# Causal gated multi-head attention with output projection, then a feed-forward block

A Trainium2 kernel in raw Bass, and a series of changes to it. Each change is traced through the code, then its result is given.

The kernel runs attention, `ffn_up` and `ffn_down`, and each engine has its own instruction stream ordered by cumulative semaphores. Attention is a software pipeline over heads: one segment attends head `main`, turns the queries and keys of `turned`, projects `projected` and loads the weights of `w`, with two buffer slots for alternate heads. The row maximum of each query is written, negated, into row `R_SHIFT` of `q_ext`, so that the score matmul subtracts it before the exponential. fp32 products are formed from high and low float32r parts. The two feed-forward stages walk eight blocks of 512 tokens, with the first and last block peeled from the loop.

## The inputs

The reference program's inputs, by name, type and shape:

~~~text
L0_attn_x: float32 [2, 2048, 256]
L0_attn_Wq: float32 [256, 1024]
L0_attn_Wk: float32 [256, 1024]
L0_attn_Wv: float32 [256, 1024]
L0_attn_Wproj: float32 [1024, 256]
L0_attn_q_rms_w: float32 [64]
L0_attn_k_rms_w: float32 [64]
L0_attn_omega: float32 [16]
L0_attn_u: float32 [16, 64]
L0_ffn_w1_w: float32 [1024, 256]
L0_ffn_w1_s: float32 [1024]
L0_ffn_w2_w: float32 [1024, 256]
L0_ffn_w2_s: float32 [1024]
L0_ffn_h1_w: float32 [1024, 1024]
L0_ffn_h1_s: float32 [1024]
L0_ffn_h2_w: float32 [1024, 1024]
L0_ffn_h2_s: float32 [1024]
L0_ffn_w3_w: float32 [256, 1024]
L0_ffn_w3_s: float32 [256]
~~~

## The kernel

This version passes the check below. Parts that the changes do not touch are left out, as marked.

~~~python
import concourse.bass as bass
from concourse import mybir
from contextlib import ExitStack
F32 = mybir.dt.float32
F32R = mybir.dt.float32r
ACT = mybir.ActivationFunctionType
ALU = mybir.AluOpType
AX = mybir.AxisListType
B, T, C = 2, 2048, 256
H, D = 16, 64
HID = 1024
P = 128
TT = T // P
KC = C // P
QB = 512
NQB = T // QB
TQ = QB // P
NEG = -1.0e30
EPS_RMS, EPS_U, EPS_LN = 1e-5, 1e-6, 1e-5
CQ, CK, CG, CV = 0, D, 2 * D, 2 * D + 1
WCOLS = 3 * D + 2
ONE = WCOLS - 1
R_BIAS, R_SHIFT = D, 96
UNITS = [(qb, kt) for qb in range(NQB) for kt in range(TQ * (qb + 1))]
MAXES = [(qt, kc) for qt in range(TT) for kc in range(qt // TQ + 1)]
NU, NM = len(UNITS), len(MAXES)
LAG = 2
LEAD = 5
PR = 4
NPJ = TT // 2
NTR = 2 * NQB + NQB
NYM = 3
NXT = TT // 2
PAIRS = H // 2
OUTS = NQB * NYM
SOFTPLUS_PARTS = 7
GATE_PARTS = SOFTPLUS_PARTS + 2
GATE = 23
IDENT_MADE = 2
GP_CONSTANTS = 20 + H + 2
BEFORE = 2 * NU
def group_end(qb):
    return sum(1 for qt, _ in MAXES if qt // TQ <= qb)
def segment_steps(main, turned, projected, more, odd, new_x):
    extra = []
    if turned:
# ... lines 47 to 94 left out
def attention(nc, x, wq, wk, wv, wproj, q_rms_w, k_rms_w, omega, u, sum_dram):
    ctx = ExitStack()
    with ctx:
        def sb(name, shape, dt=F32):
            return ctx.enter_context(nc.sbuf_tensor(name, shape, dt))
        def pb(name):
            return ctx.enter_context(nc.psum_tensor(name, [P, 512], F32))
        def sem(name):
            return ctx.enter_context(nc.semaphore(name))
# ... lines 104 to 122 left out
        k_ext = [sb(f"k_ext{i}", [P, T], F32R) for i in range(2)]
        q_ext = [sb(f"q_ext{i}", [P, T], F32R) for i in range(2)]
        q_max = [sb(f"q_max{i}", [P, T], F32R) for i in range(2)]
        bias = [sb(f"bias{i}", [P, TT, NQB]) for i in range(2)]
        away = sb("away", [P, TT, NQB])
        key_no = sb("key_no", [P, TT])
        exps = sb("exps", [P, PR, QB])
        y_tok = sb("y_tok", [P, TT, P])
        yt_hi = sb("yt_hi", [P, QB], F32R)
        yt_lo = sb("yt_lo", [P, QB], F32R)
        wp_in = sb("wp_in", [P, C])
        wp_hi = sb("wp_hi", [P, C], F32R)
        wp_lo = sb("wp_lo", [P, C], F32R)
        sumsq = sb("sumsq", [P, 2, TT])
        mean_sq = sb("mean_sq", [P, 2, TT])
        rs = sb("rs", [P, 2, TT])
        power = sb("power", [P, 2 * TT])
        g = sb("g", [P, 10, TT])
        c_hi = sb("c_hi", [P, TT], F32R)
        jc_hi = sb("jc_hi", [P, TT], F32R)
        maxes = sb("maxes", [P, TT, NQB])
        neg_max = sb("neg_max", [P, TT], F32R)
        recip = sb("recip", [P, TQ])
        omega_eff = sb("omega_eff", [P, H])
        slopes = sb("slopes", [P, H])
        u_gate = sb("u_gate", [P, H, D])
        u_norm = sb("u_norm", [P, 2, H])
        half = sb("half", [P, H])
        one = sb("one", [P, KC])
        qk_w = sb("qk_w", [P, D])
        rms_in = sb("rms_in", [P, 2, D])
        ps_s = [pb(f"ps_s{i}") for i in range(2)]
        ps_m = [pb(f"ps_m{i}") for i in range(2)]
        ps_v = pb("ps_v")
        ps_p = pb("ps_p")
        ps_t = pb("ps_t")
        ps_y = pb("ps_y")
        s_par = sem("s_par")
# ... lines 161 to 180 left out
        rs_done = sem("rs_done")
        nrm = sem("nrm")
        gate = sem("gate")
        gate_e = sem("gate_e")
        tok_done = sem("tok_done")
        tr_full = sem("tr_full")
        tr_free = sem("tr_free")
        qk_hi = sem("qk_hi")
        dup = [[sem(f"dup{i}{qb}") for qb in range(NQB)] for i in range(2)]
        mx_full = sem("mx_full")
        mx_free = sem("mx_free")
        nm_done = sem("nm_done")
        st_full = sem("st_full")
        ex_done = sem("ex_done")
        pv_done = sem("pv_done")
        rc_done = sem("rc_done")
        y_done = sem("y_done")
        ym_full = sem("ym_full")
        ym_free = sem("ym_free")
        yt_done = sem("yt_done")
        sum_out = sem("sum_out")
        def first_bank(j):
            return (ps_y, ps_v)[j % 2]
        class Segment:
            def __init__(self, main, turned, projected, h_projected, w, h_w, slot, pair=-1, hp=0, ym=0, yt=0, ym_last=0, new_x=False, batch=0):
                self.main, self.turned, self.projected, self.h_projected = main, turned, projected, h_projected
                self.w, self.h_w, self.slot, self.other = w, h_w, slot, 1 - slot
                self.pair, self.hp, self.ym, self.yt, self.ym_last, self.new_x = pair, hp, ym, yt, ym_last, new_x
                self.batch = batch
                self.steps = segment_steps(main is not None, turned is not None, projected is not None,
                                           w is not None, slot == 1, new_x)
            def attended(self, ahead):
                return (self.turned, self.other, self.pair + self.slot) if ahead else (self.main, self.slot, self.pair)
        def over_heads(eng, begin, segment, end):
            begin()
            segment(Segment(None, None, 0, 0, 1, 1, 1))
            segment(Segment(None, 0, 1, 1, 2, 2, 1))
            def pair_of(first, hp, batch):
                g = 2 * (first + hp)
                ym = NXT * (batch + 1) + OUTS * (first + hp)
                yt = NXT * (batch + 1) + NQB * (first + hp)
                h = 2 * hp
                segment(Segment(g, g + 1, g + 2, h + 2, g + 3, h + 3, 0, first + hp, hp, ym, yt, ym, batch=batch))
                return g, h, ym, yt
            for batch in range(B):
                first = batch * PAIRS
                for hp in range(PAIRS - 2):
                    g, h, ym, yt = pair_of(first, hp, batch)
                    segment(Segment(g + 1, g + 2, g + 3, h + 3, g + 4, h + 4, 1, first + hp, hp, ym, yt, ym, batch=batch))
                hp = PAIRS - 2
                g, h, ym, yt = pair_of(first, hp, batch)
                more = batch + 1 < B
                segment(Segment(g + 1, g + 2, g + 3, h + 3, g + 4 if more else None, 0, 1, first + hp, hp, ym, yt, ym, batch=batch))
                hp = PAIRS - 1
                g, ym, yt = g + 2, ym + OUTS, yt + NQB
                if more:
                    segment(Segment(g, g + 1, g + 2, 0, g + 3, 1, 0, first + hp, hp, ym + NXT, yt + NXT, ym, new_x=True, batch=batch))
                    segment(Segment(g + 1, g + 2, g + 3, 1, g + 4, 2, 1, first + hp, hp, ym + NXT, yt + NXT, ym, batch=batch))
                else:
                    segment(Segment(g, g + 1, None, 0, None, 0, 0, first + hp, hp, ym, yt, ym, batch=batch))
                    segment(Segment(g + 1, None, None, 0, None, 0, 1, first + hp, hp, ym, yt, ym, batch=batch))
                end(batch)
        block = ctx.enter_context(nc.Block())
        @block.sync
        def _(sp):
            for w, src in ((rms_in[:, 0, :], q_rms_w), (rms_in[:, 1, :], k_rms_w), (omega_eff[:], omega),
                           (u_gate[:].rearrange("p h d -> p (h d)"), u.rearrange("h d -> (h d)"))):
                sp.dma_start(w, src.partition_broadcast(P)).then_inc(s_par, 16)
            def load_weights(n, h):
                sp.wait_ge(w_done, 1 + 2 * n)
                for dst, src in ((CQ, wq), (CK, wk), (CV, wv)):
                    sp.dma_start(w_in[:, :, dst:dst + D],
                                 src[:, bass.ds(h * D, D)].rearrange("(k p) d -> p k d", p=P)).then_inc(w_load, 16)
# ... lines 254 to 258 left out
            def load_acc(batch):
                sp.dma_start(acc[:], x[batch * T:(batch + 1) * T, :].rearrange("(t p) c -> p t c", p=P)).then_inc(x_in, 16)
# ... lines 261 to 265 left out
            def segment(sg):
                if sg.main is not None and sg.slot == 0:
                    sp.wait_ge(wp_done, 1 + 2 * sg.pair)
                    sp.dma_start(wp_in[:], wproj[bass.ds(sg.hp * P, P), :]).then_inc(wp_load, 16)
                if sg.new_x:
                    for j in range(NXT):
                        load_x_rows(1, sg.ym - NXT, j)
                for qc in range(NQB):
                    if sg.turned is not None:
                        n, s = sg.turned, sg.other
                        cols = slice(qc * QB, (qc + 1) * QB)
                        sp.wait_ge(qk_hi, 1 + 2 * NQB * n + 2 * qc + 1)
                        sp.dma_start(k_split[s][0:D, cols].bitcast(F32), k_ext[s][0:D, cols].bitcast(F32)).then_inc(dup[s][qc], 16)
                        sp.wait_ge(qk_hi, 1 + 2 * NQB * n + 2 * qc + 2)
                        sp.dma_start(q_twice[s][0:D, cols].bitcast(F32), q_max[s][0:D, cols].bitcast(F32)).then_inc(dup[s][qc], 16)
                        sp.dma_start(q_twice[s][D:P, cols].bitcast(F32), q_max[s][0:D, cols].bitcast(F32)).then_inc(dup[s][qc], 16)
                if sg.w is not None:
                    load_weights(sg.w, sg.h_w)
            def end(batch):
                for qb in range(NQB):
                    sp.wait_ge(ym_free, 1 + NXT * B + OUTS * PAIRS * (batch + 1) - NYM * (NQB - 1 - qb))
                    sp.dma_start(sum_dram[batch * T + qb * QB:batch * T + (qb + 1) * QB, :].rearrange("(t p) c -> p t c", p=P),
                                 acc[:, qb * TQ:(qb + 1) * TQ, :]).then_inc(sum_out, 16)
                sp.wait_ge(sum_out, 16 * NQB * (batch + 1))
                if batch + 1 < B:
                    load_acc(batch + 1)
            over_heads(sp, begin, segment, end)
        @block.gpsimd
        def _(gp):
            made = [0]
            def link(ins):
# ... lines 297 to 300 left out
            gp.sem_inc(wp_done, 1)
            link(nc.gpsimd.memset(ident[:], 0.0))
            link(nc.gpsimd.affine_select(out=ident[:], in_=ident[:], compare_op=ALU.not_equal, fill=1.0, base=0,
                                        pattern=[[-1, P]], channel_multiplier=1))
            assert made[0] == IDENT_MADE
# ... lines 306 to 337 left out
            def split_weights(n):
                gp.wait_ge(w_load, 48 * (n + 1))
                gp.wait_ge(wg_done, n + 2)
                gp.wait_ge(pj_full, 1 + NPJ * n)
                nc.gpsimd.tensor_tensor(w_hi[:], w_in[:], one[:].unsqueeze(2).broadcast_to([P, KC, WCOLS]), ALU.mult).then_inc(w_done, 1)
                gp.wait_ge(w_done, 1 + 2 * n + 1)
                nc.gpsimd.tensor_tensor(w_lo[:], w_in[:], w_hi[:].bitcast(F32), ALU.subtract).then_inc(w_done, 1)
            def begin():
                split_weights(0)
            def segment(sg):
                for step in sg.steps:
                    if step[0] == "weights":
                        split_weights(sg.w)
                    if step[0] == "values in":
# ... lines 352 to 354 left out
                        nc.gpsimd.tensor_tensor(values[sg.other][:, :, 0:D], raw[:, :, CV:CV + D],
                                                one[:, 0:1].unsqueeze(2).broadcast_to([P, TT, D]), ALU.mult).then_inc(v_in, 1)
                    if step[0] == "square":
                        n = sg.projected
                        gp.wait_ge(pj_free, 1 + NPJ * (n + 1))
                        if sg.turned is not None:
                            gp.wait_ge(tr_free, 1 + NTR * sg.turned + 2 * NQB)
                        nc.gpsimd.tensor_tensor(k_tok[:, :, 0:D], raw[:, :, CK:CK + D], raw[:, :, CK:CK + D], ALU.mult)
                        nc.gpsimd.tensor_tensor(q_tok[:, :, 0:D], raw[:, :, CQ:CQ + D], raw[:, :, CQ:CQ + D], ALU.mult).then_inc(sq_done, 1)
# ... lines 364 to 369 left out
                    if step[0] == "output weights":
                        gp.wait_ge(wp_load, 16 * (sg.pair + 1))
                        gp.wait_ge(ym_full, 1 + sg.ym_last)
                        nc.gpsimd.tensor_tensor(wp_hi[:], wp_in[:], one[:, 0:1].broadcast_to([P, C]), ALU.mult).then_inc(wp_done, 1)
                        gp.wait_ge(wp_done, 1 + 2 * sg.pair + 1)
                        nc.gpsimd.tensor_tensor(wp_lo[:], wp_in[:], wp_hi[:].bitcast(F32), ALU.subtract).then_inc(wp_done, 1)
            over_heads(gp, begin, segment, lambda batch: None)
        @block.scalar
        def _(act):
# ... lines 379 to 392 left out
            def segment(sg):
                for step in sg.steps:
# ... lines 395 to 417 left out
                    if step[0] == "turn":
                        m, i = sg.turned, step[1]
                        cols = slice((i // 2) * QB, (i // 2 + 1) * QB)
                        dst = (k_ext, q_max)[i % 2][sg.other]
                        act.wait_ge(tr_full, 1 + NTR * m + i + 1)
                        nc.scalar.activation(dst[:, cols], ps_t[:], ACT.Copy).then_inc(qk_hi, 1)
                    if step[0] == "out" and step[2] == 0:
                        qb = step[1]
# ... lines 426 to 429 left out
        def _(dve):
# ... lines 431 to 472 left out
            link(nc.vector.reciprocal(u_norm[:, 1, :], u_norm[:, 0, :]))
            link(nc.vector.tensor_tensor(u_gate[:], u_gate[:], u_norm[:, 1, :].unsqueeze(2).broadcast_to([P, H, D]), ALU.mult))
            link(nc.vector.tensor_scalar(rms_in[:, 1, :], rms_in[:, 1, :], D ** -0.5, None, ALU.mult))
            link(nc.vector.tensor_tensor(u_gate[:], u_gate[:], rms_in[:, 1:2, :].broadcast_to([P, H, D]), ALU.mult))
            link(nc.vector.tensor_tensor(qk_w[:], rms_in[:, 0, :], rms_in[:, 1, :], ALU.mult))
            nc.vector.tensor_copy(ident_r[:], ident[:])
            nc.vector.tensor_copy(mask_kq[:], mask_f[:, 0, :])
            nc.vector.tensor_copy(mask_qk[:], mask_f[:, 1, :])
            rows = y_tok[:].rearrange("p t c -> p (t c)")
            for i in range(2):
                link(nc.vector.tensor_copy(q_ext[i][D:P, :], q_tok[D:P, :, R_BIAS + 4:R_BIAS + 5].broadcast_to([D, TT, P])))
                link(nc.vector.tensor_copy(q_ext[i][D:D + 2, :], rows[D:D + 2, :]))
            nc.vector.memset(mean_sq[:], 1.0).then_inc(s_const, 1)
            dve.sem_inc(wg_done, 1)
            dve.sem_inc(ms_done, 1)
            dve.sem_inc(gate, 1)
            dve.sem_inc(tr_free, 1)
            dve.sem_inc(mx_free, 2)
            dve.sem_inc(nm_done, 1)
            dve.sem_inc(y_done, 1)
            dve.sem_inc(nrm, 1)
            dve.wait_ge(s_const, 1)
            def gate_weights(n, h):
                dve.wait_ge(w_load, 48 * (n + 1))
                dve.wait_ge(wg_done, n + 1)
                nc.vector.tensor_tensor(wg_tmp[:], w_in[:, :, CK:CK + D],
                                        u_gate[:, bass.ds(h, 1), :].broadcast_to([P, KC, D]), ALU.mult).then_inc(wg_t, 1)
                dve.wait_ge(wg_t, n + 1)
                nc.vector.tensor_reduce(w_in[:, :, CG:CG + 1], wg_tmp[:], AX.X, ALU.add).then_inc(wg_done, 1)
            def begin():
                gate_weights(0, 0)
            def segment(sg):
                n, second = sg.main, sg.slot
                m, s = sg.turned, sg.other
                gcount = [0]
                def glink(ins):
# ... lines 509 to 511 left out
                for step in sg.steps:
# ... lines 513 to 554 left out
                    if step[0] == "turn":
                        i = step[1]
                        cols = slice((i // 2) * QB, (i // 2 + 1) * QB)
                        dve.wait_ge(qk_hi, 1 + 2 * NQB * m + i + 1)
                        dst, hi = ((k_split[s][D:P, cols], k_ext[s]), (q_ext[s][0:D, cols], q_max[s]))[i % 2]
                        nc.vector.tensor_tensor(dst, ps_t[0:D, :], hi[0:D, cols].bitcast(F32), ALU.subtract).then_inc(tr_free, 1)
                    if step[0] == "max":
                        v = step[1]
                        qt, kc = MAXES[v]
                        width = min(QB, (qt + 1) * P - kc * QB)
                        dve.wait_ge(mx_full, NM * m + v + 1)
                        if v == 0:
                            dve.wait_ge(nm_done, 1 + NQB * m)
                        nc.vector.tensor_reduce(maxes[:, qt, kc:kc + 1], ps_m[v % 2][:, 0:width], AX.X, ALU.max).then_inc(mx_free, 1)
                    if step[0] == "negmax":
                        qb = step[1]
                        dve.wait_ge(mx_free, 2 + NM * m + group_end(qb))
                        nc.vector.tensor_reduce(neg_max[:, qb * TQ:(qb + 1) * TQ], maxes[:, qb * TQ:(qb + 1) * TQ, 0:qb + 1],
                                                AX.X, ALU.max, negate=True).then_inc(nm_done, 1)
                    if step[0] == "shift":
                        qb = step[1]
                        dve.wait_ge(tr_full, 1 + NTR * m + 2 * NQB + qb + 1)
                        nc.vector.tensor_copy(q_ext[s][R_SHIFT:R_SHIFT + 1, qb * QB:(qb + 1) * QB],
                                              ps_t[R_SHIFT:R_SHIFT + 1, :]).then_inc(tr_free, 1)
                    if step[0] == "divide":
                        qb = step[1]
                        pv = ps_v[:, 0:TQ * (D + 1)].rearrange("p (t c) -> p t c", t=TQ)
                        dve.wait_ge(pv_done, BEFORE + NU * n + len([1 for q, _ in UNITS if q <= qb]))
                        dve.wait_ge(y_done, 1 + NQB * n + qb)
                        nc.vector.reciprocal(recip[:], pv[:, :, D]).then_inc(rc_done, 1)
                        dve.wait_ge(rc_done, NQB * n + qb + 1)
                        nc.vector.tensor_tensor(y_tok[:, qb * TQ:(qb + 1) * TQ, second * D:(second + 1) * D],
                                                pv[:, :, 0:D], recip[:].unsqueeze(2).broadcast_to([P, TQ, D]), ALU.mult).then_inc(y_done, 1)
                    if step[0] == "out":
                        qb, i = step[1], step[2]
                        if i == 0:
                            dve.wait_ge(yt_done, sg.yt + qb + 1)
                            nc.vector.tensor_tensor(yt_lo[:], ps_y[:], yt_hi[:].bitcast(F32), ALU.subtract).then_inc(ym_free, 1)
                        else:
                            t0 = qb * TQ + 2 * (i - 1)
                            if qb == 0 and i == 1:
                                dve.wait_ge(x_in, 16 * (sg.batch + 1))
# ... lines 597 to 601 left out
        def _(pe):
# ... lines 603 to 620 left out
            def split_product(out, pairs):
                terms = [(a, c) for (ah, al), (ch, cl) in pairs for a, c in ((ah, ch), (ah, cl), (al, ch))]
                for i, (a, c) in enumerate(terms):
                    last = nc.tensor.matmul(out, a, c, start=i == 0, stop=i == len(terms) - 1)
                return last
            def segment(sg):
                m, s = sg.turned, sg.other
                for step in sg.steps:
                    if step[0] == "new x":
                        turn_x(step[1], sg.ym - NXT, 1)
                    if step[0] == "scores":
                        u_ = step[1]
                        n, second, pair = sg.attended(step[2])
                        qb, kt = UNITS[u_]
                        diag = kt >= TQ * qb
                        off = max(0, kt - TQ * qb) * P
                        if kt == 0:
                            pe.wait_ge(tr_free, 1 + NTR * n + 2 * NQB + qb + 1)
                            pe.wait_ge(dup[second][qb], 48 * (pair + 1))
                        if u_ == 0:
                            pe.wait_ge(v_in, 1 + n + 1)
                            pe.wait_ge(bias_done, n + 1)
                        pe.wait_ge(ex_done, BEFORE + NU * n + u_ + 1 - 2)
                        out = ps_s[u_ % 2][:, off:QB]
                        q = slice(qb * QB + off, (qb + 1) * QB)
                        k = slice(kt * P, (kt + 1) * P)
                        nc.tensor.matmul(out, k_split[second][:, k], q_twice[second][:, q], start=True, stop=False)
                        last = nc.tensor.matmul(out, k_ext[second][:, k], q_ext[second][:, q], start=False, stop=not diag)
                        if diag:
                            last = nc.tensor.matmul(ps_s[u_ % 2][:, off:off + P], ident_r[:], mask_kq[:], start=False, stop=True)
                        last.then_inc(st_full, 1)
                    if step[0] == "values":
# ... lines 653 to 679 left out
                    if step[0] == "turn":
                        i = step[1]
                        if i == 0:
                            pe.wait_ge(gate, 1 + GATE * (m + 1))
                        pe.wait_ge(tr_free, 1 + NTR * m + i)
                        src = (k_tok, q_tok)[i % 2]
                        for t in range(TQ):
                            last = nc.tensor.transpose(ps_t[:, t * P:(t + 1) * P], src[:, (i // 2) * TQ + t, :], ident[:])
                        last.then_inc(tr_full, 1)
                    if step[0] == "max":
                        v = step[1]
                        qt, kc = MAXES[v]
                        if kc == 0 and qt % TQ == 0:
                            pe.wait_ge(qk_hi, 1 + 2 * NQB * m + 2 * (qt // TQ) + 2)
                        pe.wait_ge(mx_free, 2 + NM * m + v + 1 - 2)
                        width = min(QB, (qt + 1) * P - kc * QB)
                        diag = kc == qt // TQ
                        last = nc.tensor.matmul(ps_m[v % 2][:, 0:width], q_max[s][:, qt * P:(qt + 1) * P],
                                                k_ext[s][:, kc * QB:kc * QB + width], start=True, stop=not diag)
                        if diag:
                            last = nc.tensor.matmul(ps_m[v % 2][:, width - P:width], ident_r[:], mask_qk[:], start=False, stop=True)
                        last.then_inc(mx_full, 1)
                    if step[0] == "shift":
                        qb = step[1]
                        pe.wait_ge(nm_done, 1 + NQB * m + qb + 1)
                        pe.wait_ge(tr_free, 1 + NTR * m + 2 * NQB + qb)
                        for t in range(TQ):
                            col = neg_max[:, qb * TQ + t:qb * TQ + t + 1]
                            last = nc.tensor.matmul(ps_t[:, t * P:(t + 1) * P], col.broadcast_to([P, P]), ident_r[:],
                                                    start=True, stop=True)
                        last.then_inc(tr_full, 1)
                    if step[0] == "out":
                        qb, i = step[1], step[2]
                        pe.wait_ge(ym_free, 1 + sg.ym + NYM * qb + i)
                        if i == 0:
                            pe.wait_ge(y_done, 1 + NQB * sg.main + qb + 1)
                            for t in range(TQ):
                                last = nc.tensor.transpose(ps_y[:, t * P:(t + 1) * P], y_tok[:, qb * TQ + t, :], ident[:])
                        else:
                            if qb == 0:
                                pe.wait_ge(wp_done, 1 + 2 * (sg.pair + 1))
                            for t in range(2):
                                tok = slice((2 * (i - 1) + t) * P, (2 * (i - 1) + t + 1) * P)
                                last = split_product(ps_y[:, t * C:(t + 1) * C], [((yt_hi[:, tok], yt_lo[:, tok]), (wp_hi[:], wp_lo[:]))])
                        last.then_inc(ym_full, 1)
            over_heads(pe, begin, segment, lambda batch: None)
NTOK = 512
NBLK = B * T // NTOK
OC = HID // P
NT = NTOK // P
STAGES = 4
AR = 4
# ... lines 732 to 742 left out
def ffn_up(nc, sum_dram, x1_dram, w1_w, w1_s, w2_w, w2_s, h1_w, h1_s, a_dram):
    ctx = ExitStack()
    with ctx:
        def sb(name, shape, dt=F32):
            return ctx.enter_context(nc.sbuf_tensor(name, shape, dt))
        def pb(name):
            return ctx.enter_context(nc.psum_tensor(name, [P, 512], F32))
        def sem(name):
            return ctx.enter_context(nc.semaphore(name))
# ... lines 752 to 792 left out
        gelu_done = sem("up_gelu_done")
        stored = [sem(f"up_stored{i}") for i in range(AR)]
        table = [(w1_hi, w1_lo, 4 * i, True) for i in range(2)] + [(w2_hi, w2_lo, 4 * i, True) for i in range(2)] \
            + [(h1_hi, h1_lo, i, False) for i in range(OC)]
        rows = [(w, slice(4 * i * P, 4 * (i + 1) * P)) for w in (w1_w, w2_w) for i in range(2)] \
            + [(h1_w, slice(i * P, (i + 1) * P)) for i in range(OC)]
        NW = 2 * len(table)
        FIRST = 8
        assert NW == FIRST + 2 * OC
        def over_blocks(eng, first_x, body):
            first_x(0)
            body(0, True, True)
            for i in range(1, NBLK - 1):
                body(i, True, False)
            body(NBLK - 1, False, False)
        block = ctx.enter_context(nc.Block())
        def load_x(sp, i):
            rows = sum_dram[bass.ds(i * NTOK, NTOK), :].rearrange("(t p) c -> p t c", p=P)
            if not isinstance(i, int) or i > 0:
                sp.wait_ge(x1_out, 16 * i)
            sp.dma_start(x_tok[:], rows).then_inc(x_load, 16)
        def store_x1(sp, i):
            rows = x1_dram[bass.ds(i * NTOK, NTOK), :].rearrange("(t p) c -> p t c", p=P)
            sp.wait_ge(xt_full, 2 * (i + 1))
            sp.dma_start(rows, x_tok[:]).then_inc(x1_out, 16)
# ... lines 818 to 827 left out
        def _(sp):
            load_x(sp, 0)
            for i, s in enumerate((w1_s, w2_s, h1_s)):
                sp.dma_start(scale[:, i, :], s.rearrange("(o p) -> p o", p=P), allow_slow_non_contiguous=True).then_inc(par, 16)
            for i, (w, cut) in enumerate(rows):
                if i >= STAGES:
# ... lines 834 to 836 left out
            over_blocks(sp, lambda i: store_x1(sp, i), sp_body)
            sp.wait_ge(x1_out, 16 * NBLK)
            for s in stored:
                sp.wait_ge(s, 1 + 16 * (OC // AR) * NBLK)
        @block.gpsimd
        def _(gp):
            nc.gpsimd.memset(ident[:], 0.0).then_inc(made, 1)
            gp.wait_ge(made, 1)
            nc.gpsimd.affine_select(out=ident[:], in_=ident[:], compare_op=ALU.not_equal, fill=1.0, base=0,
# ... lines 846 to 851 left out
            def body(i, more, first):
                if more:
                    root(i + 1)
            over_blocks(gp, root, body)
        @block.scalar
        def _(act):
# ... lines 858 to 868 left out
            def turn_x(i):
                for e in range(2):
                    act.wait_ge(xt_full, 2 * i + e + 1)
                    nc.scalar.activation(x_hi[:, :, 2 * e * P:2 * (e + 1) * P],
                                         ps_t[e][:].rearrange("p (k t) -> p k t", k=KC), ACT.Copy).then_inc(xt_hi, 1)
            def body(i, more, first):
                for o in range(OC):
                    if first:
                        weights(FIRST + 2 * o)
                        weights(FIRST + 2 * o + 1)
                    act.wait_ge(l1_full, OC * i + o + 1)
                    if o == 0:
                        act.wait_ge(par, 48)
                    nc.scalar.activation(silu[:, o % 2, :], ps_1[o % 2][:], ACT.Silu, scale=scale[:, 0, o:o + 1]).then_inc(silu_done, 1)
                    act.wait_ge(l1_free, 2 + OC * i + o + 1)
                    nc.scalar.activation(p_hi[:, o, :], prod[:, o % 2, :], ACT.Copy).then_inc(hi_done, 1)
                for o in range(OC):
                    if o == 3 and more:
                        turn_x(i + 1)
                    act.wait_ge(l2_full, OC * i + o + 1)
                    act.wait_ge(stored[o % AR], 1 + 16 * ((OC // AR) * i + o // AR))
                    nc.scalar.activation(gelu[:, o % AR, :], ps_h[o % 2][:], ACT.Gelu, scale=scale[:, 2, o:o + 1]).then_inc(gelu_done, 1)
                if more:
                    nc.scalar.preload_act_table(ACT.Silu)
            over_blocks(act, turn_x, body)
        @block.vector
        def _(dve):
# ... lines 896 to 904 left out
            def normalise_x(i):
# ... lines 906 to 914 left out
                dve.wait_ge(bn_done, 2 * i + 2)
                nc.vector.tensor_scalar(rs[:, 0, :], mean_var[:, :, 1], EPS_LN, None, ALU.add).then_inc(var_done, 1)
                dve.wait_ge(rs_done, i + 1)
                for t in range(NT):
# ... lines 919 to 931 left out
            def body(i, more, first):
                for o in range(OC):
                    if first:
                        weights(FIRST + 2 * o)
                        weights(FIRST + 2 * o + 1)
                    dve.wait_ge(silu_done, OC * i + o + 1)
                    dve.wait_ge(lo_done, 2 + OC * i + o - 1)
                    nc.vector.scalar_tensor_tensor(prod[:, o % 2, :], ps_2[o % 2][:], scale[:, 1, o:o + 1], silu[:, o % 2, :],
                                                   ALU.mult, ALU.mult).then_inc(l1_free, 1)
                    dve.wait_ge(hi_done, OC * i + o + 1)
                    nc.vector.tensor_tensor(p_lo[:, o, :], prod[:, o % 2, :], p_hi[:, o, :].bitcast(F32), ALU.subtract).then_inc(lo_done, 1)
                if more:
                    normalise_x(i + 1)
                    turn_x(i + 1)
# ... lines 946 to 969 left out
            def body(i, more, first):
                for o in range(OC):
                    col = slice(o * P, (o + 1) * P)
                    if o == 0:
                        pe.wait_ge(xt_free, 2 + 2 * (i + 1))
                    if first:
                        weights(FIRST + 2 * o)
                        weights(FIRST + 2 * o + 1)
                    pe.wait_ge(l1_free, 2 + OC * i + o - 1)
                    split_sum(nc, ps_1[o % 2][:], [((w1_hi[:, k, col], w1_lo[:, k, col]), (x_hi[:, k, :], x_lo[:, k, :])) for k in range(KC)])
                    split_sum(nc, ps_2[o % 2][:], [((w2_hi[:, k, col], w2_lo[:, k, col]), (x_hi[:, k, :], x_lo[:, k, :]))
                                                   for k in range(KC)]).then_inc(l1_full, 1)
                if first:
                    pe.wait_ge(wt_free, NW)
                for o in range(OC):
                    col = slice(o * P, (o + 1) * P)
                    if o == 3 and more:
                        turn_x(i + 1)
                    pe.wait_ge(gelu_done, 2 + OC * i + o - 1)
                    for k in range(OC):
                        if o == 0:
                            pe.wait_ge(lo_done, 2 + OC * i + k + 1)
                        for j, (w, p) in enumerate(((h1_hi, p_hi), (h1_lo, p_hi), (h1_hi, p_lo))):
                            last = nc.tensor.matmul(ps_h[o % 2][:], w[:, k, col], p[:, k, :], start=k == 0 and j == 0,
                                                    stop=k == OC - 1 and j == 2)
                    last.then_inc(l2_full, 1)
            over_blocks(pe, turn_x, body)
def ffn_down(nc, a_dram, x1_dram, h2_w, h2_s, w3_w, w3_s, out):
    ctx = ExitStack()
    with ctx:
        def sb(name, shape, dt=F32):
            return ctx.enter_context(nc.sbuf_tensor(name, shape, dt))
        def pb(name):
            return ctx.enter_context(nc.psum_tensor(name, [P, 512], F32))
        def sem(name):
            return ctx.enter_context(nc.semaphore(name))
# ... lines 1006 to 1040 left out
        sum_done = sem("dn_sum_done")
        bn_done = sem("dn_bn_done")
        var_done = sem("dn_var_done")
        rs_done = sem("dn_rs_done")
        ln_done = sem("dn_ln_done")
        out_done = sem("dn_out_done")
        table = [(h2_hi, h2_lo, i, False) for i in range(OC)] + [(w3_hi, w3_lo, i, False) for i in range(KC)]
        rows = [(h2_w, slice(i * P, (i + 1) * P)) for i in range(OC)] + [(w3_w, slice(i * P, (i + 1) * P)) for i in range(KC)]
        NW = 2 * len(table)
        def over_blocks(eng, split_a, body):
            split_a(0)
            body(0, True, True)
            for i in range(1, NBLK - 1):
                body(i, True, False)
            body(NBLK - 1, False, False)
        def weights_at(o):
            return range(2 * (o + 1), NW if o == OC - 1 else 2 * (o + 2))
        block = ctx.enter_context(nc.Block())
        def load_a(sp, i):
            sp.dma_start(a_in[:], a_dram[:, bass.ds(i * NTOK, NTOK)].rearrange("(k p) n -> p k n", p=P)).then_inc(a_load, 16)
        def sp_body(i, more, first):
            sp = nc.sync
            sp.wait_ge(sum_done, 1 + NT * i)
            sp.dma_start(x_tok[:], x1_dram[bass.ds(i * NTOK, NTOK), :].rearrange("(t p) c -> p t c", p=P)).then_inc(x_load, 16)
            if more:
# ... lines 1066 to 1070 left out
        def _(sp):
            sp.dma_start(scale[:], h2_s.rearrange("(o p) -> p o", p=P), allow_slow_non_contiguous=True).then_inc(par, 16)
            sp.dma_start(scale_out[:], w3_s.partition_broadcast(P)).then_inc(par, 16)
            for i, (w, cut) in enumerate(rows):
# ... lines 1075 to 1079 left out
            over_blocks(sp, lambda i: None, sp_body)
            sp.wait_ge(out_done, 1 + 16 * NBLK)
        @block.gpsimd
        def _(gp):
            nc.gpsimd.memset(power[:], -0.5)
            nc.gpsimd.memset(ident[:], 0.0).then_inc(made, 1)
            gp.wait_ge(made, 1)
            nc.gpsimd.affine_select(out=ident[:], in_=ident[:], compare_op=ALU.not_equal, fill=1.0, base=0,
                                    pattern=[[-1, P]], channel_multiplier=1).then_inc(made, 1)
            def body(i, more, first):
                gp.wait_ge(var_done, i + 1)
                nc.gpsimd.tensor_tensor(rs[:, 1, :], rs[:, 0, :], power[:], ALU.pow).then_inc(rs_done, 1)
# ... lines 1092 to 1103 left out
            def split_a(i):
                act.wait_ge(a_load, 16 * (i + 1))
                for k in range(OC):
                    if k == 0:
                        act.wait_ge(l3_full, 1 + OC * i)
                    nc.scalar.activation(a_hi[:, k, :], a_in[:, k, :], ACT.Copy).then_inc(ahi_done, 1)
            def body(i, more, first):
                for o in range(OC):
                    for r in weights_at(o) if first else ():
                        weights(r)
                    act.wait_ge(l3_full, 1 + OC * i + o + 1)
                    act.wait_ge(blo_done, 2 + OC * i + o - 1)
                    nc.scalar.activation(gelu[:, o % 2, :], ps_h[o % 2][:], ACT.Gelu, scale=scale[:, o:o + 1]).then_inc(gelu_done, 1)
                    act.wait_ge(gelu_done, 2 + OC * i + o + 1)
                    if o == 0:
                        act.wait_ge(l4_full, 1 + NT * i)
                    nc.scalar.activation(b_hi[:, o, :], gelu[:, o % 2, :], ACT.Copy).then_inc(bhi_done, 1)
                if more:
                    split_a(i + 1)
            over_blocks(act, split_a, body)
        @block.vector
        def _(dve):
# ... lines 1126 to 1138 left out
            def split_a(i, tiles=range(OC)):
                for k in tiles:
                    dve.wait_ge(ahi_done, OC * i + k + 1)
                    nc.vector.tensor_tensor(a_lo[:, k, :], a_in[:, k, :], a_hi[:, k, :].bitcast(F32), ALU.subtract).then_inc(alo_done, 1)
            def body(i, more, first):
                for o in range(OC):
                    for r in weights_at(o) if first else ():
                        weights(r)
                    dve.wait_ge(bhi_done, OC * i + o + 1)
                    nc.vector.tensor_tensor(b_lo[:, o, :], gelu[:, o % 2, :], b_hi[:, o, :].bitcast(F32), ALU.subtract).then_inc(blo_done, 1)
                if more:
                    split_a(i + 1, range(OC // 4))
                dve.wait_ge(x_load, 16 * (i + 1))
                dve.wait_ge(out_done, 1 + 16 * i)
                for t in range(NT):
                    if more and t > 0:
                        split_a(i + 1, range(t * OC // 4, (t + 1) * OC // 4))
                    dve.wait_ge(l4_full, 1 + NT * i + t + 1)
                    nc.vector.tensor_tensor(y[:, t, :], ps_o[t % 2][:, 0:C], scale_out[:], ALU.mult).then_inc(l4_free, 1)
                    dve.wait_ge(l4_free, 2 + NT * i + t + 1)
                    nc.vector.tensor_tensor(y[:, t, :], y[:, t, :], x_tok[:, t, :], ALU.add).then_inc(sum_done, 1)
                dve.wait_ge(sum_done, 1 + NT * (i + 1))
                for t in range(NT):
                    last = nc.vector.bn_stats(stats[:, t, :], y[:, t, :])
                last.then_inc(bn_done, 1)
                dve.wait_ge(bn_done, 2 * i + 1)
                nc.vector.memset(rs[:, 0, :], 1.0)
                for t in range(NT):
                    last = nc.vector.bn_aggr(mean_var[:, t, :], stats[:, t, :])
                last.then_inc(bn_done, 1)
                dve.wait_ge(bn_done, 2 * i + 2)
                nc.vector.tensor_scalar(rs[:, 0, :], mean_var[:, :, 1], EPS_LN, None, ALU.add).then_inc(var_done, 1)
                dve.wait_ge(rs_done, i + 1)
                for t in range(NT):
                    last = nc.vector.tensor_scalar(y[:, t, :], y[:, t, :], mean_var[:, t, 0:1], rs[:, 1, t:t + 1],
                                                   ALU.subtract, ALU.mult)
                last.then_inc(ln_done, 1)
# ... lines 1176 to 1191 left out
            def body(i, more, first):
                for o in range(OC):
                    col = slice(o * P, (o + 1) * P)
                    if first:
                        for r in weights_at(o):
                            weights(r)
                        pe.wait_ge(wt_free, 2 * (o + 1))
                    pe.wait_ge(gelu_done, 2 + OC * i + o - 1)
                    for k in range(OC):
                        if o == 0:
                            pe.wait_ge(alo_done, 1 + OC * i + k + 1)
                        for j, (w, p) in enumerate(((h2_hi, a_hi), (h2_lo, a_hi), (h2_hi, a_lo))):
                            last = nc.tensor.matmul(ps_h[o % 2][:], w[:, k, col], p[:, k, :], start=k == 0 and j == 0,
                                                    stop=k == OC - 1 and j == 2)
                    last.then_inc(l3_full, 1)
                if first:
                    pe.wait_ge(wt_free, NW)
                for t in range(NT):
                    tok = slice(t * P, (t + 1) * P)
                    pe.wait_ge(l4_free, 2 + NT * i + t - 1)
                    for k in range(OC):
                        if t == 0:
                            pe.wait_ge(blo_done, 2 + OC * i + k + 1)
                        for j, (p, w) in enumerate(((b_hi, w3_hi), (b_hi, w3_lo), (b_lo, w3_hi))):
                            last = nc.tensor.matmul(ps_o[t % 2][:, 0:C], p[:, k, tok], w[:, k, :], start=k == 0 and j == 0,
                                                    stop=k == OC - 1 and j == 2)
                    last.then_inc(l4_full, 1)
            over_blocks(pe, lambda i: None, body)
def program(nc, a, out):
    attended = nc.dram_tensor("attended", (B * T, C), F32, kind="Internal").ap()
    x1 = nc.dram_tensor("x1", (B * T, C), F32, kind="Internal").ap()
    hidden = nc.dram_tensor("hidden", (HID, B * T), F32, kind="Internal").ap()
# ... lines 1224 to 1228 left out
SHAPES = {"L0_attn_x": (B * T, C), "L0_attn_Wq": (C, H * D), "L0_attn_Wk": (C, H * D), "L0_attn_Wv": (C, H * D),
# ... lines 1230 to 1233 left out
def kernel(**inputs):
# ... lines 1235 to 1240 left out
    for name, shape in SHAPES.items():
        a = _np.ascontiguousarray(inputs[name]).reshape(shape)
        arrays[f"in_{name}_dram"] = a
        aps[name] = nc.dram_tensor(f"in_{name}_dram", a.shape, _mybir.dt.from_np(a.dtype), kind="ExternalInput").ap()
    out = nc.dram_tensor("out_0_dram", (B * T, C), _mybir.dt.float32, kind="ExternalOutput").ap()
# ... lines 1246 to 1249 left out
~~~

## The check

Each version is built for the chip and then run in the instruction-level simulator with its race detector on. The run must end, and the outputs must be finite and agree with the reference within bounds. A version can fail by a data race (a PSUM bank conflict among them), a semaphore race, a deadlock, NaN or inf, wrong values, a read of memory that it has not written, or a refusal by the build. The simulator fills memory that was never written with NaN and refuses most reads of bytes that still belong to an earlier tile.

## Change 1, to the kernel above

~~~diff
--- before.py
+++ after.py
@@ -141,7 +141,8 @@
         c_hi = sb("c_hi", [P, TT], F32R)
         jc_hi = sb("jc_hi", [P, TT], F32R)
         maxes = sb("maxes", [P, TT, NQB])
-        neg_max = sb("neg_max", [P, TT], F32R)
+        neg_max = sb("neg_max", [P, TT])
+        shift_rows = sb("shift_rows", [TQ, 2, P], F32R)
         recip = sb("recip", [P, TQ])
         omega_eff = sb("omega_eff", [P, H])
         slopes = sb("slopes", [P, H])
@@ -190,6 +191,8 @@
         mx_full = sem("mx_full")
         mx_free = sem("mx_free")
         nm_done = sem("nm_done")
+        row_made = sem("row_made")
+        row_in = [sem(f"row_in{i}") for i in range(2)]
         st_full = sem("st_full")
         ex_done = sem("ex_done")
         pv_done = sem("pv_done")
@@ -224,7 +227,7 @@
                 return g, h, ym, yt
             for batch in range(B):
                 first = batch * PAIRS
-                for hp in range(PAIRS - 2):
+                with eng.Fori(0, PAIRS - 2) as hp:
                     g, h, ym, yt = pair_of(first, hp, batch)
                     segment(Segment(g + 1, g + 2, g + 3, h + 3, g + 4, h + 4, 1, first + hp, hp, ym, yt, ym, batch=batch))
                 hp = PAIRS - 2
@@ -281,6 +284,11 @@
                         sp.dma_start(q_twice[s][D:P, cols].bitcast(F32), q_max[s][0:D, cols].bitcast(F32)).then_inc(dup[s][qc], 16)
                 if sg.w is not None:
                     load_weights(sg.w, sg.h_w)
+                if sg.turned is not None:
+                    for qb in range(NQB):
+                        sp.wait_ge(row_made, NQB * sg.turned + qb + 1)
+                        sp.dma_start(q_ext[sg.other][R_SHIFT:R_SHIFT + 1, qb * QB:(qb + 1) * QB].bitcast(F32).rearrange("o (t p) -> o t p", t=TQ),
+                                     shift_rows[:, qb % 2, :].bitcast(F32)).then_inc(row_in[qb % 2], 16)
             def end(batch):
                 for qb in range(NQB):
                     sp.wait_ge(ym_free, 1 + NXT * B + OUTS * PAIRS * (batch + 1) - NYM * (NQB - 1 - qb))
@@ -489,6 +497,8 @@
             dve.sem_inc(tr_free, 1)
             dve.sem_inc(mx_free, 2)
             dve.sem_inc(nm_done, 1)
+            for done in row_in:
+                dve.sem_inc(done, 16)
             dve.sem_inc(y_done, 1)
             dve.sem_inc(nrm, 1)
             dve.wait_ge(s_const, 1)
@@ -574,8 +584,10 @@
                     if step[0] == "shift":
                         qb = step[1]
                         dve.wait_ge(tr_full, 1 + NTR * m + 2 * NQB + qb + 1)
-                        nc.vector.tensor_copy(q_ext[s][R_SHIFT:R_SHIFT + 1, qb * QB:(qb + 1) * QB],
-                                              ps_t[R_SHIFT:R_SHIFT + 1, :]).then_inc(tr_free, 1)
+                        dve.wait_ge(row_in[qb % 2], 16 + 16 * (NQB // 2 * m + qb // 2))
+                        nc.vector.tensor_copy(shift_rows[:, qb % 2, :], ps_t[0:TQ, 0:P]).then_inc(row_made, 1)
+                        dve.wait_ge(row_made, NQB * m + qb + 1)
+                        dve.sem_inc(tr_free, 1)
                     if step[0] == "divide":
                         qb = step[1]
                         pv = ps_v[:, 0:TQ * (D + 1)].rearrange("p (t c) -> p t c", t=TQ)
@@ -635,7 +647,7 @@
                         diag = kt >= TQ * qb
                         off = max(0, kt - TQ * qb) * P
                         if kt == 0:
-                            pe.wait_ge(tr_free, 1 + NTR * n + 2 * NQB + qb + 1)
+                            pe.wait_ge(row_in[qb % 2], 16 + 16 * (NQB // 2 * n + qb // 2 + 1))
                             pe.wait_ge(dup[second][qb], 48 * (pair + 1))
                         if u_ == 0:
                             pe.wait_ge(v_in, 1 + n + 1)
@@ -703,11 +715,7 @@
                         qb = step[1]
                         pe.wait_ge(nm_done, 1 + NQB * m + qb + 1)
                         pe.wait_ge(tr_free, 1 + NTR * m + 2 * NQB + qb)
-                        for t in range(TQ):
-                            col = neg_max[:, qb * TQ + t:qb * TQ + t + 1]
-                            last = nc.tensor.matmul(ps_t[:, t * P:(t + 1) * P], col.broadcast_to([P, P]), ident_r[:],
-                                                    start=True, stop=True)
-                        last.then_inc(tr_full, 1)
+                        nc.tensor.transpose(ps_t[0:TQ, 0:P], neg_max[:, qb * TQ:(qb + 1) * TQ], ident[:]).then_inc(tr_full, 1)
                     if step[0] == "out":
                         qb, i = step[1], step[2]
                         pe.wait_ge(ym_free, 1 + sg.ym + NYM * qb + i)
~~~

The change transposes neg_max into TQ rows of ps_t, stages them in shift_rows, moves them by DMA into row R_SHIFT of q_ext, and runs the head-pair loop with eng.Fori. Two things are to be checked: whether the row_in waits order each DMA before slot reuse and before the score matmuls, and whether the sync queue's order, load_weights before row DMAs, lets every wait be met.

`dve.sem_inc(done, 16)` starts both counters at 16, and each row DMA adds 16 to `row_in[qb % 2]`, two per head on each counter. Before writing slot `qb % 2` the vector engine waits for `16 + 16 * (NQB // 2 * m + qb // 2)`: 16, 16, 32, 32 at m = 0. That is the preset plus every earlier DMA out of the slot. The next DMA on a counter needs a later `row_made`, so each counter has one in flight and its full count means landed. The score matmul waits for one DMA more, 32 for block 0 of head 0, which is its own row.

On the sync queue `load_weights(sg.w, sg.h_w)` needs `w_done` at 1 + 2 * sg.w, given by the split of the preceding head's weights, one segment earlier (for w = 1, in `begin`). `gate_weights` therefore has its `w_load` DMAs issued before the queue stops at `row_made`. Row DMAs go in qb order: staging qb = 2 needs no row DMA later than qb = 0's, already issued, and qb = 0 needs the preceding head's qb = 2. None of these waits needs a later entry of the queue. `row_made` follows `tr_full`, which the tensor engine raises after the score matmuls of the slot's preceding head, so the row is free when its DMA starts. In the device loop the segments keep the same flags for every hp, and the new waits are linear in `turned`.

Verdict: it passes the check.

Result: the version passed the check.

## Change 2, to the kernel above

~~~diff
--- before.py
+++ after.py
@@ -224,7 +224,7 @@
                 return g, h, ym, yt
             for batch in range(B):
                 first = batch * PAIRS
-                for hp in range(PAIRS - 2):
+                with eng.Fori(0, PAIRS - 2) as hp:
                     g, h, ym, yt = pair_of(first, hp, batch)
                     segment(Segment(g + 1, g + 2, g + 3, h + 3, g + 4, h + 4, 1, first + hp, hp, ym, yt, ym, batch=batch))
                 hp = PAIRS - 2
@@ -802,7 +802,7 @@
         def over_blocks(eng, first_x, body):
             first_x(0)
             body(0, True, True)
-            for i in range(1, NBLK - 1):
+            with eng.Fori(1, NBLK - 1) as i:
                 body(i, True, False)
             body(NBLK - 1, False, False)
         block = ctx.enter_context(nc.Block())
@@ -1050,7 +1050,7 @@
         def over_blocks(eng, split_a, body):
             split_a(0)
             body(0, True, True)
-            for i in range(1, NBLK - 1):
+            with eng.Fori(1, NBLK - 1) as i:
                 body(i, True, False)
             body(NBLK - 1, False, False)
         def weights_at(o):
~~~

The change replaces three Python loops, over head pairs in attention and over the middle blocks in ffn_up and ffn_down, with eng.Fori device loops. Two things are to be checked: whether every wait value and slice built from hp, h or i stays valid when the index is a register, and whether each segment or body emits instructions that are right for every iteration of its loop.

`PAIRS - 2` is 6, so hp runs from 0 to 5. `g = 2 * (first + hp)`, `h = 2 * hp`, ym and yt are constants plus multiples of hp, and waits such as `1 + NTR * n + 2 * NQB + qb + 1` stay of that form. Slices that follow an index use `bass.ds`, as in `src[:, bass.ds(h * D, D)]` and `sum_dram[bass.ds(i * NTOK, NTOK), :]`. The largest head is h + 4 = 14, below 16, and block i + 1 = 7 ends at row 4096. `load_x` takes its wait for a register through `not isinstance(i, int)`.

Both looped segments have main, turned, projected and w set and new_x unset, in slots 0 and 1, so `segment_steps` gets the same arguments for every hp; the None and new_x cases stay outside the loop. `NU` and `NM` are 40, so `ps_s[u_ % 2]` and `ps_m[v % 2]` start every head on the first of their two banks. `body(i, True, False)` has fixed flags for i = 1 to 6, and `OC` = 8 and `NT` = 4 restart `o % AR` and `t % 2` at 0. One emitted trip serves all.

Verdict: it passes the check.

Result: the version passed the check.

## Change 3, on top of change 1

~~~diff
--- before.py
+++ after.py
@@ -647,7 +647,7 @@
                         diag = kt >= TQ * qb
                         off = max(0, kt - TQ * qb) * P
                         if kt == 0:
-                            pe.wait_ge(row_in[qb % 2], 16 + 16 * (NQB // 2 * n + qb // 2 + 1))
+                            pe.wait_ge(tr_free, 1 + NTR * n + 2 * NQB + qb + 1)
                             pe.wait_ge(dup[second][qb], 48 * (pair + 1))
                         if u_ == 0:
                             pe.wait_ge(v_in, 1 + n + 1)
@@ -810,7 +810,7 @@
         def over_blocks(eng, first_x, body):
             first_x(0)
             body(0, True, True)
-            for i in range(1, NBLK - 1):
+            with eng.Fori(1, NBLK - 1) as i:
                 body(i, True, False)
             body(NBLK - 1, False, False)
         block = ctx.enter_context(nc.Block())
@@ -1058,7 +1058,7 @@
         def over_blocks(eng, split_a, body):
             split_a(0)
             body(0, True, True)
-            for i in range(1, NBLK - 1):
+            with eng.Fori(1, NBLK - 1) as i:
                 body(i, True, False)
             body(NBLK - 1, False, False)
         def weights_at(o):
~~~

The change makes the first score matmul of each query block wait on tr_free instead of row_in, and turns the block loops of ffn_up and ffn_down into eng.Fori loops. Two things are to be checked: whether the tr_free count implies that row R_SHIFT of q_ext has landed, and whether the waits and slices in both body functions hold with i in a register.

Take query block 1 of head n = 0. Its score step now waits for `tr_free` at 1 + 8 + 1 + 1 = 11. The vector engine adds that count with `dve.sem_inc(tr_free, 1)` once `row_made` reports its copy into `shift_rows` slot 1. The sync engine starts the row DMA on the same `row_made`, and that DMA reports only on `row_in[1]`.

So 11 proves the staging copy, not the row. Before that copy the vector engine had asked `row_in[1]` for 16, the preset. It asks for 32 only in its shift of qb = 3, whose `tr_free` count is 13; the tensor engine's own shift of qb = 3 waits for 12. `dup[second][qb]` counts DMAs into `k_split` and `q_twice`.

In the feed-forward bodies i runs from 1 to 6, slices use `bass.ds(i * NTOK, NTOK)` and waits such as `OC * i + o + 1` are linear in i, so that place holds. In attention the matmul of `k_ext[second][:, k]` with `q_ext[second][:, q]` can read columns 512 to 1023 of row `R_SHIFT` while the DMA still writes them.

Verdict: it fails with a data race.

Result: the version failed with a data race.

~~~text
RaceCondition: Single-core race (core 0)
READ(q_ext0) without proper synchronization with prior op WRITE(q_ext0) that updates row_in1 to 32, but this READ only waited on row_in1 >= 16. The prior op is SDMA packets on HWDGE queue of SP (qSPDynamicHW) engines 0,1,2,3 (#35 on engine 0).
Prior Instruction I-106 :  SP DMACopy wait:S[row_made]>=2 out=[dt.float32@q_ext0_set+197120:[[2048, 1], [128, 4], [1, 128]]] in=[dt.float32@shift_rows_set+128:[[256, 4], [1, 1], [1, 128]]] queue=qSPDynamicHW mode=Copy oob_is_err=True cce_op=AluOpType.bypass single_packet=False ant_dge_precooked=False  update:S[row_in1]+=16
[cut]
~~~

## Change 4, on top of change 1

~~~diff
--- before.py
+++ after.py
@@ -192,7 +192,7 @@
         mx_free = sem("mx_free")
         nm_done = sem("nm_done")
         row_made = sem("row_made")
-        row_in = [sem(f"row_in{i}") for i in range(2)]
+        row_in = sem("row_in")
         st_full = sem("st_full")
         ex_done = sem("ex_done")
         pv_done = sem("pv_done")
@@ -288,7 +288,9 @@
                     for qb in range(NQB):
                         sp.wait_ge(row_made, NQB * sg.turned + qb + 1)
                         sp.dma_start(q_ext[sg.other][R_SHIFT:R_SHIFT + 1, qb * QB:(qb + 1) * QB].bitcast(F32).rearrange("o (t p) -> o t p", t=TQ),
-                                     shift_rows[:, qb % 2, :].bitcast(F32)).then_inc(row_in[qb % 2], 16)
+                                     shift_rows[:, qb % 2, :].bitcast(F32)).then_inc(row_in, 16)
+                if sg.w is not None:
+                    load_weights(sg.w, sg.h_w)
             def end(batch):
                 for qb in range(NQB):
                     sp.wait_ge(ym_free, 1 + NXT * B + OUTS * PAIRS * (batch + 1) - NYM * (NQB - 1 - qb))
@@ -497,8 +499,7 @@
             dve.sem_inc(tr_free, 1)
             dve.sem_inc(mx_free, 2)
             dve.sem_inc(nm_done, 1)
-            for done in row_in:
-                dve.sem_inc(done, 16)
+            dve.sem_inc(row_in, 16)
             dve.sem_inc(y_done, 1)
             dve.sem_inc(nrm, 1)
             dve.wait_ge(s_const, 1)
@@ -584,7 +585,7 @@
                     if step[0] == "shift":
                         qb = step[1]
                         dve.wait_ge(tr_full, 1 + NTR * m + 2 * NQB + qb + 1)
-                        dve.wait_ge(row_in[qb % 2], 16 + 16 * (NQB // 2 * m + qb // 2))
+                        dve.wait_ge(row_in, 16 + 16 * (NQB * m + qb - 1))
                         nc.vector.tensor_copy(shift_rows[:, qb % 2, :], ps_t[0:TQ, 0:P]).then_inc(row_made, 1)
                         dve.wait_ge(row_made, NQB * m + qb + 1)
                         dve.sem_inc(tr_free, 1)
@@ -647,7 +648,7 @@
                         diag = kt >= TQ * qb
                         off = max(0, kt - TQ * qb) * P
                         if kt == 0:
-                            pe.wait_ge(row_in[qb % 2], 16 + 16 * (NQB // 2 * n + qb // 2 + 1))
+                            pe.wait_ge(row_in, 16 + 16 * (NQB * n + qb + 1))
                             pe.wait_ge(dup[second][qb], 48 * (pair + 1))
                         if u_ == 0:
                             pe.wait_ge(v_in, 1 + n + 1)
@@ -810,7 +811,7 @@
         def over_blocks(eng, first_x, body):
             first_x(0)
             body(0, True, True)
-            for i in range(1, NBLK - 1):
+            with eng.Fori(1, NBLK - 1) as i:
                 body(i, True, False)
             body(NBLK - 1, False, False)
         block = ctx.enter_context(nc.Block())
@@ -1058,7 +1059,7 @@
         def over_blocks(eng, split_a, body):
             split_a(0)
             body(0, True, True)
-            for i in range(1, NBLK - 1):
+            with eng.Fori(1, NBLK - 1) as i:
                 body(i, True, False)
             body(NBLK - 1, False, False)
         def weights_at(o):
~~~

The change merges the two row_in semaphores into one, adds a load_weights call after the row DMAs beside the earlier one, and uses eng.Fori for both FFN block loops. Two things are to be checked: whether w_load counts and w_in contents match what gate_weights and split_weights expect, and whether each row_in threshold proves that the particular row DMA it stands for has landed.

The first segment is `Segment(None, None, 0, 0, 1, 1, 1)`: turned is None and w is 1. The sync engine skips the row loop and calls `load_weights(1, 1)` twice in succession. Each call waits for `w_done` at 3, which `split_weights(0)` supplies after its own wait for `w_load` at 48. The first call's three DMAs would carry `w_load` to 96, the second call's to 144.

Nothing between the two sets of DMAs waits for `w_load`. The second Wq load writes the `CQ` columns of `w_in` with only `w_load` at 48 established, while the first Wq load may be in flight; sharing a queue does not order their writes. The counts also run ahead: `gate_weights` for head 2 waits for 144, already reached with head 1's weights in `w_in`.

The single `row_in` is a second fault. DMAs of qb = 0 and qb = 1 can be in flight together, so the wait for 32 at qb = 2 of head 0 can be filled partly by qb = 1. No row DMA is issued in the first segment, so the two unordered writes of `w_in` come first.

Verdict: it fails with a data race.

Result: the version failed with a data race.

~~~text
RaceCondition: Single-core race (core 0)
WRITE(w_in) without proper synchronization with prior op WRITE(w_in) that updates w_load to 64, but this WRITE only waited on w_load >= 48. Both are SDMA packets (numbered per (queue, engine) ring, over the whole run, in the order their producers registered them): prior is packets on HWDGE queue of SP (qSPDynamicHW) engines 0,1,2,3,4,5,6,7,8,9,10,11,12,13,14,15 (#16 on engine 0); current is packets on HWDGE queue of SP (qSPDynamicHW) engines 0,1,2,3,4,5,6,7,8,9,10,11,12,13,14,15 (#19 on engine 0): same ring (engine 0), but no packet from #16 up to (not including) #19 carries DMB or WB, and a b [cut]
[cut]
~~~

## Change 5, on top of change 1

~~~diff
--- before.py
+++ after.py
@@ -192,7 +192,7 @@
         mx_free = sem("mx_free")
         nm_done = sem("nm_done")
         row_made = sem("row_made")
-        row_in = [sem(f"row_in{i}") for i in range(2)]
+        row_in = sem("row_in")
         st_full = sem("st_full")
         ex_done = sem("ex_done")
         pv_done = sem("pv_done")
@@ -288,7 +288,7 @@
                     for qb in range(NQB):
                         sp.wait_ge(row_made, NQB * sg.turned + qb + 1)
                         sp.dma_start(q_ext[sg.other][R_SHIFT:R_SHIFT + 1, qb * QB:(qb + 1) * QB].bitcast(F32).rearrange("o (t p) -> o t p", t=TQ),
-                                     shift_rows[:, qb % 2, :].bitcast(F32)).then_inc(row_in[qb % 2], 16)
+                                     shift_rows[:, qb % 2, :].bitcast(F32)).then_inc(row_in, 16)
             def end(batch):
                 for qb in range(NQB):
                     sp.wait_ge(ym_free, 1 + NXT * B + OUTS * PAIRS * (batch + 1) - NYM * (NQB - 1 - qb))
@@ -497,8 +497,7 @@
             dve.sem_inc(tr_free, 1)
             dve.sem_inc(mx_free, 2)
             dve.sem_inc(nm_done, 1)
-            for done in row_in:
-                dve.sem_inc(done, 16)
+            dve.sem_inc(row_in, 16)
             dve.sem_inc(y_done, 1)
             dve.sem_inc(nrm, 1)
             dve.wait_ge(s_const, 1)
@@ -584,7 +583,7 @@
                     if step[0] == "shift":
                         qb = step[1]
                         dve.wait_ge(tr_full, 1 + NTR * m + 2 * NQB + qb + 1)
-                        dve.wait_ge(row_in[qb % 2], 16 + 16 * (NQB // 2 * m + qb // 2))
+                        dve.wait_ge(row_in, 16 + 16 * (NQB * m + qb - 1))
                         nc.vector.tensor_copy(shift_rows[:, qb % 2, :], ps_t[0:TQ, 0:P]).then_inc(row_made, 1)
                         dve.wait_ge(row_made, NQB * m + qb + 1)
                         dve.sem_inc(tr_free, 1)
@@ -647,7 +646,7 @@
                         diag = kt >= TQ * qb
                         off = max(0, kt - TQ * qb) * P
                         if kt == 0:
-                            pe.wait_ge(row_in[qb % 2], 16 + 16 * (NQB // 2 * n + qb // 2 + 1))
+                            pe.wait_ge(row_in, 16 + 16 * (NQB * n + qb + 1))
                             pe.wait_ge(dup[second][qb], 48 * (pair + 1))
                         if u_ == 0:
                             pe.wait_ge(v_in, 1 + n + 1)
@@ -810,7 +809,7 @@
         def over_blocks(eng, first_x, body):
             first_x(0)
             body(0, True, True)
-            for i in range(1, NBLK - 1):
+            with eng.Fori(1, NBLK - 1) as i:
                 body(i, True, False)
             body(NBLK - 1, False, False)
         block = ctx.enter_context(nc.Block())
@@ -1058,7 +1057,7 @@
         def over_blocks(eng, split_a, body):
             split_a(0)
             body(0, True, True)
-            for i in range(1, NBLK - 1):
+            with eng.Fori(1, NBLK - 1) as i:
                 body(i, True, False)
             body(NBLK - 1, False, False)
         def weights_at(o):
~~~

The change replaces the two row_in semaphores with a single one, recomputes the waits on it, and uses eng.Fori for the block loops of ffn_up and ffn_down. Two things are to be checked: whether each row_in threshold proves that the particular DMA it stands for has finished while another may be in flight, and whether the waits and slices in both body functions hold with i in a register.

For head 0 the preset is 16, and the vector engine's wait `16 + 16 * (NQB * m + qb - 1)` is 0, 16, 32, 48 for qb = 0 to 3. Staging qb = 0 and qb = 1 therefore needs no row DMA to land. The sync engine waits only for `row_made` between its row DMAs, so those of qb = 0 and qb = 1 can both be in flight on `row_in`.

At qb = 2 the wait for 32 is meant to show that qb = 0's DMA has left slot 0. Either DMA can supply the 16. The slowest dimension of each access pattern that is not of size 1 has size 4, and the Trainium skill's page "DMA: Bandwidth & Descriptors" says that such a DMA uses four engines while the issuing sequencer posts the other 12 counts at once. Two DMAs give 16 + 24 = 40 before any byte lands.

The feed-forward bodies hold: i = 1 to 6 enters as `bass.ds(i * NTOK, NTOK)` and linear waits, and the buffer choices shown do not use i. The copy for qb = 2 can overwrite slot 0 of `shift_rows` while qb = 0's DMA still reads it.

Verdict: it fails with a semaphore race.

Result: the version failed with a semaphore race.

~~~text
SemaphoreRace: DVE (I-4230) waits for semaphore $142 row_in >= 32, which can be met by SP (I-104) (incremented it to 32) and also by SP (I-106) (incremented it to 48): on hardware the wait may pass after either.
~~~
